# A change to a kernel

A Trainium2 kernel in raw Bass. Each change is traced through the code before it is run; then its result is given, and at the end why.

## The inputs

From the reference program:

~~~python
kernel_name = 'mk_seq_preln_d1_jaxref_r8_125f78'
~~~

The reference program's inputs, by name, type and shape:

~~~text
L0_attn_x: float32 [1, 2048, 128]
L0_attn_W_qkv: float32 [128, 3072]
L0_attn_b_qkv: float32 [3072]
L0_attn_W_out: float32 [1024, 128]
L0_attn_b_out: float32 [128]
L0_ffn_Wq: float32 [128, 128]
L0_ffn_bq: float32 [128]
L0_ffn_Wk: float32 [128, 128]
L0_ffn_bk: float32 [128]
L0_ffn_Wv: float32 [128, 128]
L0_ffn_bv: float32 [128]
L0_ffn_Wo: float32 [128, 128]
L0_ffn_bo: float32 [128]
L0_ffn_router_w: float32 [128, 1]
L0_ffn_router_b: float32 [1]
L0_ffn_W1: float32 [4, 128, 512]
L0_ffn_b1: float32 [4, 512]
L0_ffn_W2: float32 [4, 512, 128]
L0_ffn_b2: float32 [4, 128]
L0_ffn_ln1_g: float32 [128]
L0_ffn_ln1_b: float32 [128]
L0_ffn_ln2_g: float32 [128]
L0_ffn_ln2_b: float32 [128]
~~~

## The kernel

This version passes the check below. Parts that the changes do not touch are left out, as marked.

~~~python
from contextlib import ExitStack
import numpy as np
import concourse.bass as bass
from concourse import mybir
F32 = mybir.dt.float32
F32R = mybir.dt.float32r
I32 = mybir.dt.int32
ACT = mybir.ActivationFunctionType
ALU = mybir.AluOpType
AX = mybir.AxisListType
S = 2048
DM = 128
NT = S // 128
CW = 512
NC = S // CW
QT = CW // 128
EPS = 1e-5
# ... lines 18 to 28 stand in the diff
STEPS2 = NT
SCALE2 = D2 ** -0.5
VW = 16
MROW = 3 * D2
E, FF = 4, 512
FT = FF // 128
LOADS1 = 4
# ... lines 36 to 38 left out
COUPLES = [(q, kc) for kc in range(NC) for q in range(QT)]
EARLY1 = 6
def last_item1(k, j):
# ... lines 42 to 44 left out
    if j == 2 and k + 2 < CHUNKS1:
        return ("Q", k + 2)
    if j in (3, 6) and k // NC + 1 < PAIRS:
        half = 0 if j == 3 else 1
# ... lines 49 to 57 stand in the diff
        to, n = k + 1, EARLY1 + n
    else:
        to, n = k + 2, n - (len(COUPLES) - EARLY1)
    return (to, *COUPLES[n]) if to < CHUNKS1 else None
def start1():
    tiles = [[("couple", 0, q, kc) for q in range(QT)] for kc in range(NC)]
    early = [("couple", 1, *c) for c in COUPLES[:EARLY1]]
    return ([("T", c) for c in range(NC)] + [("Q", 0), ("K", 0, 0), ("V", 0, 0), ("V", 0, 1), ("K", 0, 1)] + tiles[0]
            + [("K", 0, 2)] + tiles[1] + [("K", 0, 3), ("V", 0, 2), ("V", 0, 3)] + tiles[2] + [("Q", 1)] + tiles[3]
            + [("rows",)] + early[:3] + [("fin", 0)] + early[3:])
def uses1():
    uses = []
    def use(it):
        if it[0] == "couple":
            uses.extend([("max", *it[1:], h) for h in range(2)])
        else:
            uses.append(it)
    for it in start1():
        use(it)
    for k in range(CHUNKS1):
        for j in range(STEPS1):
            for half in range(2):
# ... lines 80 to 93 stand in the diff
    q, kc = divmod((t + EARLY2) % STEPS2, NC)
    if to >= BLOCKS2:
        return [], []
    return [(to, h, q, kc) for h in (2, 3)], [(to, h, q, kc) for h in (0, 1)]
def experts(c):
    items = [("h", c, 0, f) for f in range(FT)]
# ... lines 100 to 104 left out
    return items
FF_STEPS = (2, 4, 5, 6, 7, 8, 9, 10, 11, 13, 14)
def items2(n, t):
# ... lines 108 to 115 stand in the diff
        items.append(("o", n - 1))
    if t == 4 and n + 2 < BLOCKS2:
        items.append(("Q2", n + 2))
    if t == MAX2_STEPS and n + 1 < BLOCKS2:
        items.append(("fin2", n + 1))
    if c > 0:
        if g == 0:
            items += {5: [("ot", c - 1)], 7: [("wo", c - 1)], 14: [("xt", c - 1)], 15: [("rk", c - 1)]}.get(t, [])
        elif t in FF_STEPS:
            k = FF_STEPS.index(t) + len(FF_STEPS) * (g - 1)
# ... lines 126 to 136 stand in the diff
def uses2():
    uses = start2()
# ... lines 139 to 144 left out
USES = uses1() + uses2()
# ... lines 146 to 148 left out
def build(nc, x, w_pairs, wout_pairs, bqk_pairs, bv_pairs, b_out, pos, wqk_groups, wv2, bqk_groups, bv2,
          parts, w_o, b_o, router_w, router_b, w1, b1, w2, b2, ln1_g, ln1_b, ln2_g, ln2_b, identity, out):
    ctx = ExitStack()
    with ctx:
        def sb(name, shape, dt=F32):
            return ctx.enter_context(nc.sbuf_tensor(name, shape, dt))
        def sem(name):
            return ctx.enter_context(nc.semaphore(name))
        k_all = sb("k_all", [128, 4, S], F32R)
        khi, klo = k_all[:, 0:2, :], k_all[:, 2:4, :]
        q_all = sb("q_all", [128, 2 * NC, CW], F32R)
        qhi, qlo = q_all[:, 0:NC, :], q_all[:, NC:2 * NC, :]
        mrow = sb("mrow", [128, 2, CW], F32R)
        onesw = sb("onesw", [128, 128], F32R)
        ones64 = sb("ones64", [128, 64])
        v1 = sb("v1", [128, 2, NT, 128])
        prob = sb("prob", [128, SLOTS1, 2, CW])
        accp = sb("accp", [128, 2, 2, CW])
        oraw = sb("oraw", [128, 2, CW])
        ssum = sb("ssum", [128, CW])
        rec = sb("rec", [128, CW])
        onorm = sb("onorm", [128, CW])
        kf = sb("kf", [128, CW])
# ... lines 172 to 175 left out
        v2 = v1[:].rearrange("p a t n -> p (a t n)").rearrange("p (t h n) -> p t h n", t=NT, h=H2)
        w1_sb = w_all[:].rearrange("p a n -> p (a n)")[:, 0:E * FF].rearrange("p (e n) -> p e n", e=E)
        o2 = accp[:].rearrange("p a b c -> p (a b c)").rearrange("p (t n) -> p t n", t=NT)
        rounded = sb("rounded", [128, CW], F32R)
# ... lines 180 to 182 left out
        xnt = sb("xnt", [128, S])
# ... lines 184 to 187 left out
        parts_sb = sb("parts_sb", [128, 2])
# ... lines 189 to 220 left out
        sc = [ctx.enter_context(nc.psum_tensor(f"scores{h}", [128, 2, CW], F32)) for h in range(2)]
        acc_o = ctx.enter_context(nc.psum_tensor("acc_o", [128, CW], F32))
        ring = [ctx.enter_context(nc.psum_tensor(f"ring{n}", [128, CW], F32)) for n in range(RING)]
        ld, pair0_dma, pairs_dma = sem("ld"), sem("pair0_dma"), sem("pairs_dma")
        full = [sem(f"full{b}") for b in range(RING)]
        free = [sem(f"free{b}") for b in range(RING)]
        tokens_ready = sem("tokens_ready")
        var_ready, std_ready = sem("var_ready"), sem("std_ready")
        dve_own = sem("dve_own")
        sc_ready = [sem(f"sc_ready{u}") for u in range(2)]
        exp_done, pv_done, o_copied = sem("exp_done"), sem("pv_done"), sem("o_copied")
        pool_acc, dve_acc = sem("pool_acc"), sem("dve_acc")
        rec_ready, onorm_ready, row_ready = sem("rec_ready"), sem("onorm_ready"), sem("row_ready")
        mx_ready, m_dma = sem("mx_ready"), sem("m_dma")
        qh_ready, kh_ready, kl_ready = sem("qh_ready"), sem("kh_ready"), sem("kl_ready")
# ... lines 236 to 242 stand in the diff
        mx2_ready, m2_dma = sem("mx2_ready"), sem("m2_dma")
        pool_own = sem("pool_own")
        stats3, stats4, rstd3, rstd4 = sem("stats3"), sem("stats4"), sem("rstd3"), sem("rstd4")
        x_ready, mask_ready, ff_ready = sem("x_ready"), sem("mask_ready"), sem("ff_ready")
        out_ready, out_dma = sem("out_ready"), [sem(f"out_dma{a}") for a in range(2)]
# ... lines 248 to 251 left out
        def wait_full(engine, key):
            engine.wait_ge(full[bank_of(key)], nth(key))
        def wait_free(engine, key):
            engine.wait_ge(free[bank_of(key)], nth(key))
# ... lines 256 to 261 left out
        def _(pe):
# ... lines 263 to 269 left out
            def half(h):
                return slice(64 * h, 64 * h + 64)
# ... lines 272 to 298 left out
            def rows2():
                pe.wait_ge(ld2, 16 * LOADS2)
                pe.wait_ge(ld3, 16 * LOADS3)
                bank = begin(("rows2",))
                end(nc.tensor.matmul(bank[:, 0:DM], bv2_sb[:, 0:1].to_broadcast([128, 128]), wo_sb[:], start=True, stop=True),
                    ("rows2",))
            def couple(k, q, kc):
                p, c = k // NC, k % NC
                pe.wait_ge(qh_ready, k + 1)
                pe.wait_ge(kh_ready, NC * p + kc + 1)
                for h in range(2):
                    bank = begin(("max", k, q, kc, h))
                    end(nc.tensor.matmul(bank[:], qhi[half(h), c, q * 128:(q + 1) * 128],
                                         khi[half(h), p % 2, kc * CW:(kc + 1) * CW], start=True, stop=True),
                        ("max", k, q, kc, h))
# ... lines 314 to 317 left out
            def scores(T):
# ... lines 319 to 335 left out
            def values(T):
                k, t = T // NT, T % NT
                p = k // NC
                pe.wait_ge(exp_done, T + 1)
                if t == 0 and k > 0:
                    pe.wait_ge(o_copied, k)
                if t % QT == 0:
                    wait_free(pe, ("V", p, t // QT))
                for h in range(2):
                    last = nc.tensor.matmul(acc_o[half(h), :], v1[:, p % 2, t, half(h)], prob[:, T % SLOTS1, h, :],
# ... lines 346 to 360 stand in the diff
            def item1(it):
                kind = it[0]
# ... lines 363 to 372 left out
                elif kind == "couple":
                    couple(*it[1:])
                elif kind == "fin":
# ... lines 376 to 415 stand in the diff
                pe.wait_ge(s_ready, c + 1)
                bank = begin(("T2", c))
# ... lines 418 to 420 left out
            def q2_proj(n):
                c, g = divmod(n, GROUPS)
                wait_free(pe, ("T2", c))
                bank = begin(("Q2", n))
                end(nc.tensor.matmul(bank[:], wqk_sb[:, g, 0:128], xnt[:, c * CW:(c + 1) * CW], start=True, stop=True), ("Q2", n))
            def k2_proj(g, b):
                wait_free(pe, ("T2", b))
# ... lines 428 to 430 left out
            def v2_proj(b):
                wait_free(pe, ("T2", b))
                bank = begin(("V2", b))
                for q in range(QT):
                    t = b * QT + q
                    last = nc.tensor.matmul(bank[:, q * 128:(q + 1) * 128], xnt[:, t * 128:(t + 1) * 128], wv2_sb[:],
                                            start=True, stop=True)
# ... lines 438 to 447 stand in the diff
                bank = begin(("fin2", n))
                end(nc.tensor.transpose(bank[0:16, 0:128], mx[:, 0:16], ident[:]), ("fin2", n))
            def scores2(T, u):
                n, t = divmod(T, STEPS2)
                if T > 0:
# ... lines 453 to 462 stand in the diff
                if n == 0 and t % QT == 0:
                    wait_free(pe, ("V2", t // QT))
                if t == 0:
# ... lines 466 to 472 stand in the diff
                        h = 2 * u + i
                        last = nc.tensor.matmul(acc_o[32 * h:32 * h + VW, :], v2[:, t, 4 * (n % GROUPS) + h, :],
# ... lines 475 to 482 left out
            def o_turn(c):
                wait_free(pe, ("o", GROUPS * c + GROUPS - 1))
# ... lines 485 to 514 left out
            def expert_out(c, e, q):
# ... lines 516 to 519 left out
                    last = nc.tensor.matmul(bank[:, 0:DM], hid[:, e % 2, f, q * 128:(q + 1) * 128], w2_sb[:, e, f, :],
                                            start=(f == 0), stop=(f == FT - 1))
# ... lines 522 to 528 stand in the diff
                elif kind == "K2":
                    k2_proj(*it[1:])
# ... lines 531 to 545 left out
                    router(it[1])
                elif kind == "h":
# ... lines 548 to 553 stand in the diff
            scores2(0, 0)
            scores2(0, 1)
# ... lines 556 to 569 left out
        def _(act):
            def deviation(n):
                act.wait_ge(var_ready, n)
                nc.scalar.activation(std[:], std[:], ACT.Sqrt).then_inc(std_ready, 1)
            def v_copy(p, b):
                wait_full(act, ("V", p, b))
                nc.scalar.activation(v1[:, p % 2, b * QT:(b + 1) * QT, :], ring[bank_of(("V", p, b))][:]
                                     .rearrange("p (t n) -> p t n", t=QT), ACT.Copy).then_inc(free[bank_of(("V", p, b))], 1)
            def sums_copy(k):
                wait_full(act, ("sums", k))
                if k > 0:
                    act.wait_ge(rec_ready, QT * k)
                nc.scalar.activation(ssum[:], ring[bank_of(("sums", k))][:], ACT.Copy).then_inc(free[bank_of(("sums", k))], 1)
            def exps(T):
                act.wait_ge(sc_ready[T % 2], 2 * (T // 2) + 2)
                if T >= SLOTS1:
                    old = T - SLOTS1
                    act.wait_ge(pv_done, old // 2 + 1)
                    if old % NT <= POOL_ADDS:
                        act.wait_ge(pool_acc, pool_adds(old))
                    else:
                        act.wait_ge(dve_acc, dve_adds(old))
                nc.scalar.activation(prob[:, T % SLOTS1, :, :], sc[T % 2][:, :, :], ACT.Exp, scale=SCALE1).then_inc(exp_done, 1)
            def copy_o1(k):
                act.wait_ge(pv_done, STEPS1 * (k + 1))
# ... lines 595 to 619 stand in the diff
                    act.wait_ge(pv2_done, T - 1)
                nc.scalar.activation(prob2[:, u, T % 2, :, :], sc[u][:, :, :], ACT.Exp, scale=SCALE2).then_inc(exp2_done[u], 1)
            def copy_o2(n):
# ... lines 623 to 625 left out
                nc.scalar.activation(oraw[:, n % 2, :], acc_o[:], ACT.Copy).then_inc(o2_copied, 1)
            def copy_side(key, to, bank):
                wait_full(act, key)
                nc.scalar.activation(to, bank, ACT.Copy).then_inc(free[bank_of(key)], 1)
            def item2(it):
                kind = it[0]
                bank = ring[bank_of(it)]
# ... lines 633 to 638 stand in the diff
                    copy_side(it, xnt[:, it[1] * CW:(it[1] + 1) * CW], bank[:])
                elif kind == "h":
                    c, e, f = it[1:]
                    wait_full(act, it)
                    if E * c + e >= 2:
# ... lines 644 to 649 stand in the diff
            exps2(0, 0)
            exps2(0, 1)
# ... lines 652 to 663 left out
        def _(pool):
            def split_keys(p, b):
                n = NC * p + b
                wait_free(pool, ("K", p, b))
                cols = slice(b * CW, (b + 1) * CW)
                nc.gpsimd.tensor_tensor(khi[:, p % 2, cols], kf[:], zero[:].to_broadcast([128, CW]), ALU.subtract).then_inc(kh_ready, 1)
                pool.wait_ge(kh_ready, n + 1)
                nc.gpsimd.tensor_tensor(klo[:, p % 2, cols], kf[:], khi[:, p % 2, cols].bitcast(F32),
                                        ALU.subtract).then_inc(kl_ready, 1)
            def add(T):
                k, t = T // NT, T % NT
                pool.wait_ge(exp_done, T + 1)
                if t == 1:
                    if k >= 2:
                        wait_full(pool, ("sums", k - 2))
                    nc.gpsimd.tensor_tensor(accp[:, k % 2], prob[:, (T - 1) % SLOTS1], prob[:, T % SLOTS1], ALU.add).then_inc(pool_acc, 1)
                else:
                    pool.wait_ge(pool_acc, pool_adds(T) - 1)
                    nc.gpsimd.tensor_tensor(accp[:, k % 2], accp[:, k % 2], prob[:, T % SLOTS1], ALU.add).then_inc(pool_acc, 1)
            def normalise(k):
                pool.wait_ge(o_copied, k + 1)
                pool.wait_ge(rec_ready, QT * (k + 1))
# ... lines 686 to 711 stand in the diff
                ins.then_inc(pool_own, 1)
                pool.wait_ge(pool_own, own[0])
# ... lines 714 to 717 left out
            def deviations(stage, c, measured, ready):
                v = lnv[:, NC * stage + c]
                pool.wait_ge(measured, c + 1)
                link(nc.gpsimd.tensor_scalar(v[:, 0, :], mv[:, c * QT:(c + 1) * QT, 1], EPS, None, ALU.add))
                link(nc.gpsimd.tensor_tensor(v[:, 1, :], v[:, 0, :], halves[:], ALU.pow))
                link(nc.gpsimd.tensor_tensor(v[:, 2, :], v[:, 1, :], v[:, 1, :], ALU.mult))
# ... lines 724 to 745 stand in the diff
                nc.gpsimd.tensor_tensor(tokens_of(s_sb, c), tokens_of(s_sb, c), all_tokens(0), ALU.add).then_inc(s_row, 1)
                nc.gpsimd.tensor_tensor(tokens_of(x1, c), tokens_of(x1, c), all_tokens(4), ALU.add).then_inc(x1b_ready, 1)
            def normalised3(c):
# ... lines 749 to 757 left out
                nc.gpsimd.tensor_tensor(tokens_of(s_sb, c), tokens_of(s_sb, c), all_tokens(2), ALU.add).then_inc(x_ready, 1)
# ... lines 759 to 771 left out
            def normalised4(c):
# ... lines 773 to 775 left out
                for q in range(QT):
                    t = c * QT + q
                    last = nc.gpsimd.tensor_scalar(ff[:, c % 2, q, :], ff[:, c % 2, q, :], mv[:, t, 0:1], v[:, 4, q:q + 1],
                                                   ALU.subtract, ALU.mult)
# ... lines 780 to 790 stand in the diff
            for n in range(BLOCKS2):
                c, g = divmod(n, GROUPS)
# ... lines 793 to 856 left out
        def _(dve):
            own = [0]
            def link(ins):
                own[0] += 1
                ins.then_inc(dve_own, 1)
                dve.wait_ge(dve_own, own[0])
# ... lines 863 to 884 left out
            def open_(key):
                wait_full(dve, key)
                return ring[bank_of(key)]
            def done(last, key):
                last.then_inc(free[bank_of(key)], 1)
            def tokens1(c):
                bank = open_(("T", c))
                done(nc.vector.tensor_copy(xnt[:, c * CW:(c + 1) * CW], bank[:]), ("T", c))
# ... lines 893 to 907 left out
            def couple(k, q, kc):
                for h in range(2):
                    bank = open_(("max", k, q, kc, h))
                    done(nc.vector.reduce_max(mxp1[k % 2][:, h * QT + q, kc:kc + 1], bank[:], AX.X), ("max", k, q, kc, h))
            def mred(k):
                q, kc = COUPLES[-1]
                for h in range(2):
                    wait_free(dve, ("max", k, q, kc, h))
                if k > 0:
                    wait_free(dve, ("fin", k - 1))
                nc.vector.reduce_max(mx[:, 0:8], mxp1[k % 2], AX.X).then_inc(mx_ready, 1)
# ... lines 919 to 923 left out
            def rows2():
                bank = open_(("rows2",))
                done(nc.vector.tensor_tensor(tail_rows[:, 0, :], tail_rows[:, 0, :], bank[:, 0:DM], ALU.add), ("rows2",))
            def rows1():
                bank = open_(("rows",))
                done(nc.vector.tensor_tensor(row_sb[:], row_sb[:], bank[:, 0:DM], ALU.add), ("rows",))
# ... lines 930 to 932 left out
            def add(T):
                k = T // NT
                dve.wait_ge(exp_done, T + 1)
                if T % NT == POOL_ADDS + 1:
                    dve.wait_ge(pool_acc, POOL_ADDS * (k + 1))
                else:
                    dve.wait_ge(dve_acc, dve_adds(T) - 1)
                nc.vector.tensor_tensor(accp[:, k % 2], accp[:, k % 2], prob[:, T % SLOTS1], ALU.add).then_inc(dve_acc, 1)
            def reciprocals(k, q):
                wait_free(dve, ("sums", k))
                if k > 0:
                    dve.wait_ge(onorm_ready, k)
                cols = slice(q * 128, (q + 1) * 128)
                nc.vector.reciprocal(rec[:, cols], ssum[:, cols]).then_inc(rec_ready, 1)
            def y(k):
                c = k % NC
                bank = open_(("y", k))
                if k >= NC:
                    wait_free(dve, ("y", k - NC))
                else:
                    dve.wait_ge(row_ready, 1)
                done(nc.vector.tensor_tensor(x1[:, c * QT:(c + 1) * QT, :], x1[:, c * QT:(c + 1) * QT, :],
                                             bank[:].rearrange("p (t n) -> p t n", t=QT), ALU.add), ("y", k))
            def item1(it):
# ... lines 957 to 975 left out
            dve.wait_ge(ld, 16 * LOADS1)
            norm(1, xn_tok, x1).then_inc(tokens_ready, 1)
# ... lines 978 to 1006 stand in the diff
                link(last)
                for q in range(QT):
# ... lines 1009 to 1014 left out
            def norm2(c):
                dve.wait_ge(rstd_ready, c + 1)
                for q in range(QT):
                    t = c * QT + q
                    last = nc.vector.tensor_scalar(s_sb[:, t, :], x1[:, t, :], mv[:, t, 0:1], lnv[:, c, 4, q:q + 1],
                                                   ALU.subtract, ALU.mult)
                last.then_inc(s_ready, 1)
# ... lines 1022 to 1041 stand in the diff
                done(nc.vector.reduce_max(mxp2[n % 2][:, h * QT + q, kc:kc + 1], bank[:], AX.X), key)
            def mred2(n):
                for x in ([("max2", *x) for couple2 in tiles2(n - 1, MAX2_STEPS - 1) for x in couple2] if n > 0 else
                          [("max2", 0, h, QT - 1, NC - 1) for h in (0, 1)]):
                    wait_free(dve, x)
                if n > 0:
                    wait_free(dve, ("fin2", n - 1))
                nc.vector.reduce_max(mx[:, 0:16], mxp2[n % 2], AX.X).then_inc(mx2_ready, 1)
            def fin2(n):
                if n > 0:
                    dve.wait_ge(m2_dma, 64 * n)
                else:
                    dve.wait_ge(m_dma, 32 * CHUNKS1)
                bank = open_(("fin2", n))
                done(nc.vector.tensor_scalar(m_rows[0:16, :], bank[0:16, 0:128], -1.0, None, ALU.mult), ("fin2", n))
            def o_rows(n):
                c, g = divmod(n, GROUPS)
                bank = open_(("o", n))
                rows = bank[:].rearrange("p (t h r) -> p t h r", t=QT, h=4)
# ... lines 1061 to 1080 left out
            def router(c):
                key, whole, quarter, tmp = (keys[:, r, c * QT:(c + 1) * QT] for r in range(4))
# ... lines 1083 to 1105 left out
            def normalised3(c):
# ... lines 1107 to 1113 left out
                nc.vector.tensor_tensor(chunk_of(s_sb, c), chunk_of(s_sb, c), all_tokens2(2), ALU.add).then_inc(x_ready, 1)
            def normalised4(c):
# ... lines 1116 to 1122 left out
                link(last)
                link(nc.vector.tensor_tensor(ff[:, c % 2], ff[:, c % 2], all_tokens2(3), ALU.mult))
# ... lines 1125 to 1131 stand in the diff
                elif kind == "K2":
                    plus_bias(it, bqk_sb[:, it[1], 1:2])
# ... lines 1134 to 1140 left out
                    o_proj(it[1])
                elif kind == "rk":
# ... lines 1143 to 1156 stand in the diff
                    if t == MAX2_STEPS and n + 1 < BLOCKS2:
                        mred2(n + 1)
# ... lines 1159 to 1182 left out
def kernel(**inputs):
# ... lines 1184 to 1195 left out
    def thrice(cols, one):
        c = cols.reshape(-1, GROUPS, 4, D2)
        rows = np.zeros((c.shape[0], GROUPS, 4, 32), f)
        for n in range(3):
            rows[..., n * D2:(n + 1) * D2] = c
        rows[..., MROW] = one
# ... lines 1202 to 1219 left out
~~~

## The check

Each version is built for the chip and then run in the instruction-level simulator with its race detector on. The run must end, and the outputs must be finite and agree with the reference within bounds. A version can fail by a data race, a semaphore race, a deadlock, NaN or inf, wrong values, a read of memory that it has not written, or a refusal by the build. The simulator fills memory that was never written with NaN and refuses most reads of bytes that still belong to an earlier tile.

## Change 1, to the kernel above

~~~diff
--- before.py
+++ after.py
@@ -18,11 +18,14 @@
 H1, D1 = 16, 64
 PAIRS = H1 // 2
 CHUNKS1 = PAIRS * NC
+LAST1 = CHUNKS1 - 1
 STEPS1 = NT // 2
 SCALE1 = D1 ** -0.5
 SLOTS1 = 8
 POOL_ADDS = 11
 DVE_ADDS = 4
+LAST_POOL_ADDS = 7
+LAST_DVE_ADDS = 7
 H2, D2 = 16, 8
 GROUPS = H2 // 4
 BLOCKS2 = NC * GROUPS
@@ -49,9 +52,27 @@
         return ("K", k // NC + 1, 2 * c + half) if c < 2 else ("V", k // NC + 1, 2 * (c - 2) + half)
     if j == 5 and k + 1 < CHUNKS1:
         return ("fin", k + 1)
-    if j == 7 and k > 0:
+    if j == (7 if k < LAST1 else 4) and k > 0:
         return ("y", k - 1)
     return None
+def recip_quarters(k, j):
+    if k < LAST1:
+        return [j - 2] if 2 <= j < 2 + QT else []
+    return {2: [0, 1], 3: [2, 3]}.get(j, [])
+LATE1 = {(2, 0): [("rows2",)],
+         (CHUNKS1 - 2, 3): [("T2", 0)], (CHUNKS1 - 2, 4): [("K2", 0, 0)], (CHUNKS1 - 2, 5): [("Q2", 0)],
+         (CHUNKS1 - 2, 6): [("K2", 1, 0)],
+         (CHUNKS1 - 1, 0): [("Q2", 1)], (CHUNKS1 - 1, 2): [("V2", 0)], (CHUNKS1 - 1, 3): [("T2", 1)],
+         (CHUNKS1 - 1, 4): [("K2", 0, 1)], (CHUNKS1 - 1, 5): [("K2", 1, 1), ("V2", 1)], (CHUNKS1 - 1, 6): [("T2", 2)],
+         (CHUNKS1 - 1, 7): [("K2", 0, 2), ("K2", 1, 2)]}
+def tiles_late1(k, j, half):
+    if k < LAST1:
+        return []
+    tiles = [("max2", 0, h, q, kc) for kc in range(2) for q in range(QT) for h in (2, 3, 0, 1)]
+    n = 2 * j + half
+    if n < 8:
+        return tiles[2 * n:2 * n + 2]
+    return tiles[16 + 4 * (n - 11):16 + 4 * (n - 10)] if 11 <= n < 15 else []
 def couple1(k, j, half):
     n = 2 * j + half
     if n < len(COUPLES) - EARLY1:
@@ -80,14 +101,15 @@
                 cp = couple1(k, j, half)
                 if cp:
                     use(("couple", *cp))
+                uses += tiles_late1(k, j, half)
             it = last_item1(k, j)
             if it:
                 use(it)
-    use(("sums", CHUNKS1 - 1))
-    use(("y", CHUNKS1 - 1))
-    use(("rows2",))
+            uses += LATE1.get((k, j), [])
     return uses
 MAX2_STEPS = 12
+KEYS2 = (0, 2, 1, 3)
+SPLIT_BY_DVE = [("K2", 0, 3)]
 EARLY2 = STEPS2 - MAX2_STEPS
 def tiles2(n, t):
     to = n + 1 if t < MAX2_STEPS else n + 2
@@ -108,8 +130,8 @@
     c, g = divmod(n, GROUPS)
     items = []
     if n < 2:
-        if n == 0 and t in (1, 3, 6):
-            items.append(("V2", {1: 1, 3: 2, 6: 3}[t]))
+        if n == 0 and t in (3, 6):
+            items.append(("V2", {3: 2, 6: 3}[t]))
         if t in (5, 7, 8, 9):
             items.append(("K2", n + 2, (5, 7, 8, 9).index(t)))
     if t == 1 and n > 0:
@@ -126,11 +148,11 @@
             items += experts(c - 1)[k:k + 1]
     return items
 def start2():
-    early = [("max2", n, h, q, kc) for n, q in ((1, 0),) for kc in range(NC) for h in (2, 3, 0, 1)]
-    tiles = [[("max2", 0, h, q, kc) for q in range(QT) for h in (2, 3, 0, 1)] for kc in range(NC)]
-    return ([("T2", c) for c in range(NC)] + [("K2", 0, 0), ("Q2", 0), ("K2", 0, 1), ("V2", 0)] + tiles[0] + [("K2", 0, 2)]
-            + tiles[1] + [("K2", 0, 3), ("Q2", 1)] + tiles[2][:8] + [("K2", 1, 0), ("K2", 1, 1)] + tiles[2][8:]
-            + [("K2", 1, 2)] + tiles[3][:8] + [("K2", 1, 3)] + tiles[3][8:] + early[:4] + [("fin2", 0)] + early[4:])
+    def tiles(kc):
+        return [("max2", 0, h, q, kc) for q in range(QT) for h in (2, 3, 0, 1)]
+    early = [("max2", 1, h, 0, kc) for kc in range(NC) for h in (2, 3, 0, 1)]
+    return ([("sums", LAST1)] + tiles(2)[:6] + [("y", LAST1)] + tiles(2)[6:] + [("T2", 3), ("K2", 0, 3)] + early[:4]
+            + tiles(3) + early[4:8] + [("fin2", 0), ("K2", 1, 3)] + early[8:])
 def end2():
     c = NC - 1
     return [("o", BLOCKS2 - 1), ("ot", c), ("wo", c), ("xt", c), ("rk", c)] + experts(c)
@@ -236,7 +258,8 @@
         blank = sem("blank")
         ld2, w1_ld, ld3 = sem("ld2"), sem("w1_ld"), sem("ld3")
         stats2, rstd_ready, s_ready, x1b_ready, s_row = sem("stats2"), sem("rstd_ready"), sem("s_ready"), sem("x1b_ready"), sem("s_row")
-        v2_ones, k2_ready, q2_ready, rounded_ready = sem("v2_ones"), sem("k2_ready"), sem("q2_ready"), sem("rounded_ready")
+        v2_ones, q2_ready, rounded_ready = sem("v2_ones"), sem("q2_ready"), sem("rounded_ready")
+        k2_ready = [sem(f"k2_ready{g}") for g in range(GROUPS)]
         sc2_ready = [sem(f"sc2_ready{u}") for u in range(2)]
         exp2_done = [sem(f"exp2_done{u}") for u in range(2)]
         pv2_done, o2_copied, rs2_ready = sem("pv2_done"), sem("o2_copied"), sem("rs2_ready")
@@ -346,15 +369,19 @@
                                             start=(t == 0), stop=(t == NT - 1))
                 return last
             def sums(k):
-                pe.wait_ge(dve_acc, DVE_ADDS * (k + 1))
+                pe.wait_ge(dve_acc, DVE_ADDS * (k + 1) if k < LAST1 else DVE_ADDS * k + LAST_DVE_ADDS)
                 bank = begin(("sums", k))
+                if k == LAST1:
+                    pe.wait_ge(pool_acc, POOL_ADDS * k + LAST_POOL_ADDS)
+                    for h in range(2):
+                        nc.tensor.matmul(bank[half(h), :], ones64[:], accp[:, 1 - k % 2, h, :], start=True, stop=False)
                 for h in range(2):
-                    last = nc.tensor.matmul(bank[half(h), :], ones64[:], accp[:, k % 2, h, :], start=True, stop=True)
+                    last = nc.tensor.matmul(bank[half(h), :], ones64[:], accp[:, k % 2, h, :], start=(k < LAST1), stop=True)
                 end(last, ("sums", k))
             def y(k):
-                pe.wait_ge(onorm_ready, k + 1)
                 bank = begin(("y", k))
                 for q in range(QT):
+                    pe.wait_ge(onorm_ready, k + 1 if k < LAST1 else k + 1 + q)
                     last = nc.tensor.matmul(bank[:, q * 128:(q + 1) * 128], onorm[:, q * 128:(q + 1) * 128],
                                             wout_sb[:, k // NC, :], start=True, stop=True)
                 end(last, ("y", k))
@@ -376,40 +403,8 @@
                     fin(it[1])
                 elif kind == "sums":
                     sums(it[1])
-                elif kind == "rows2":
-                    rows2()
                 else:
                     y(it[1])
-            pe.wait_ge(ld, 16 * LOADS1)
-            pe.wait_ge(tokens_ready, 1)
-            for it in start1():
-                if it == ("Q", 0):
-                    for c in range(NC):
-                        wait_free(pe, ("T", c))
-                    pe.wait_ge(pair0_dma, 16 * 2)
-                elif it == ("rows",):
-                    pe.wait_ge(pairs_dma, 16 * 3)
-                item1(it)
-            pe.wait_ge(blank, 4)
-            scores(0)
-            scores(1)
-            for k in range(CHUNKS1):
-                for j in range(STEPS1):
-                    for n in range(2):
-                        T = NT * k + 2 * (j + 1) + n
-                        if T < NT * CHUNKS1:
-                            scores(T)
-                        cp = couple1(k, j, n)
-                        if cp:
-                            couple(*cp)
-                    values(NT * k + 2 * j)
-                    values(NT * k + 2 * j + 1).then_inc(pv_done, 1)
-                    it = last_item1(k, j)
-                    if it:
-                        item1(it)
-            sums(CHUNKS1 - 1)
-            y(CHUNKS1 - 1)
-            rows2()
             def quarter(h):
                 return slice(32 * h, 32 * h + 32)
             def tokens2(c):
@@ -438,10 +433,10 @@
                 end(last, ("V2", b))
             def max2(n, h, q, kc):
                 pe.wait_ge(q2_ready, n + 1)
-                pe.wait_ge(k2_ready, NC * (n % GROUPS) + kc + 1)
+                pe.wait_ge(k2_ready[n % GROUPS], kc + 1)
                 bank = begin(("max2", n, h, q, kc))
                 end(nc.tensor.matmul(bank[:], q_all[quarter(h), n % 4, q * 128:(q + 1) * 128],
-                                     k_all[quarter(h), n % GROUPS, kc * CW:(kc + 1) * CW], start=True, stop=True),
+                                     k_all[quarter(h), KEYS2[n % GROUPS], kc * CW:(kc + 1) * CW], start=True, stop=True),
                     ("max2", n, h, q, kc))
             def fin2(n):
                 pe.wait_ge(mx2_ready, n + 1)
@@ -453,10 +448,10 @@
                     pe.wait_ge(exp2_done[u], T)
                 if t == 0:
                     pe.wait_ge(m2_dma, 64 * (n + 1))
-                    pe.wait_ge(k2_ready, NC * (n % GROUPS + 1))
+                    pe.wait_ge(k2_ready[n % GROUPS], NC)
                 for i in range(2):
                     h = 2 * u + i
-                    nc.tensor.matmul(sc[u][:, i, :], k_all[quarter(h), n % GROUPS, t * 128:(t + 1) * 128],
+                    nc.tensor.matmul(sc[u][:, i, :], k_all[quarter(h), KEYS2[n % GROUPS], t * 128:(t + 1) * 128],
                                      q_all[quarter(h), n % 4, :], start=True, stop=True).then_inc(sc2_ready[u], 1)
             def values2(T):
                 n, t = divmod(T, STEPS2)
@@ -466,7 +461,7 @@
                     if n > 0:
                         pe.wait_ge(o2_copied, n)
                     else:
-                        pe.wait_ge(v2_ones, 1)
+                        pe.wait_ge(v2_ones, 2)
                 for u in range(2):
                     pe.wait_ge(exp2_done[u], T + 1)
                     for i in range(2):
@@ -522,7 +517,13 @@
                 end(last, ("yo", c, e, q))
             def item2(it):
                 kind = it[0]
-                if kind == "T2":
+                if kind == "rows2":
+                    rows2()
+                elif kind == "sums":
+                    sums(it[1])
+                elif kind == "y":
+                    y(it[1])
+                elif kind == "T2":
                     tokens2(it[1])
                 elif kind == "Q2":
                     q2_proj(it[1])
@@ -548,6 +549,37 @@
                     hidden(*it[1:])
                 else:
                     expert_out(*it[1:])
+            pe.wait_ge(ld, 16 * LOADS1)
+            pe.wait_ge(tokens_ready, 1)
+            for it in start1():
+                if it == ("Q", 0):
+                    for c in range(NC):
+                        wait_free(pe, ("T", c))
+                    pe.wait_ge(pair0_dma, 16 * 2)
+                elif it == ("rows",):
+                    pe.wait_ge(pairs_dma, 16 * 3)
+                item1(it)
+            pe.wait_ge(blank, 4)
+            scores(0)
+            scores(1)
+            for k in range(CHUNKS1):
+                for j in range(STEPS1):
+                    for n in range(2):
+                        T = NT * k + 2 * (j + 1) + n
+                        if T < NT * CHUNKS1:
+                            scores(T)
+                        cp = couple1(k, j, n)
+                        if cp:
+                            couple(*cp)
+                        for it in tiles_late1(k, j, n):
+                            item2(it)
+                    values(NT * k + 2 * j)
+                    values(NT * k + 2 * j + 1).then_inc(pv_done, 1)
+                    it = last_item1(k, j)
+                    if it:
+                        item1(it)
+                    for it in LATE1.get((k, j), []):
+                        item2(it)
             for it in start2():
                 item2(it)
             pe.wait_ge(o_copied, CHUNKS1)
@@ -595,25 +627,6 @@
                 if k > 0:
                     act.wait_ge(onorm_ready, k)
                 nc.scalar.activation(oraw[:, 0, :], acc_o[:], ACT.Copy).then_inc(o_copied, 1)
-            deviation(1)
-            for it in start1():
-                if it[0] == "V":
-                    v_copy(*it[1:])
-            exps(0)
-            exps(1)
-            for k in range(CHUNKS1):
-                for j in range(STEPS1):
-                    for n in range(2):
-                        T = NT * k + 2 * (j + 1) + n
-                        if T < NT * CHUNKS1:
-                            exps(T)
-                    it = last_item1(k, j)
-                    if it and it[0] == "V":
-                        v_copy(*it[1:])
-                    elif it and it[0] == "sums":
-                        sums_copy(it[1])
-                copy_o1(k)
-            sums_copy(CHUNKS1 - 1)
             def exps2(T, u):
                 act.wait_ge(sc2_ready[u], 2 * (T + 1))
                 if T >= 2:
@@ -633,6 +646,8 @@
                 if kind == "V2":
                     b = it[1]
                     copy_side(it, v2[:, b * QT:(b + 1) * QT, :, 0:D2], bank[:].rearrange("p (t h n) -> p t h n", t=QT, h=H2))
+                elif it == ("T2", NC - 1):
+                    copy_side(it, xnt[:, it[1] * CW:(it[1] + 1) * CW], bank[:])
                 elif kind == "ot":
                     copy_side(it, ot[:, it[1] % 2, :], bank[:])
                 elif kind == "xt":
@@ -644,6 +659,26 @@
                         wait_full(act, ("yo", *divmod(E * c + e - 2, E), QT - 1))
                     nc.scalar.activation(hid[:, e % 2, f, :], bank[:], ACT.Relu,
                                          bias=b1_sb[:, e * FT + f:e * FT + f + 1]).then_inc(free[bank_of(it)], 1)
+            deviation(1)
+            for it in start1():
+                if it[0] == "V":
+                    v_copy(*it[1:])
+            exps(0)
+            exps(1)
+            for k in range(CHUNKS1):
+                for j in range(STEPS1):
+                    for n in range(2):
+                        T = NT * k + 2 * (j + 1) + n
+                        if T < NT * CHUNKS1:
+                            exps(T)
+                    it = last_item1(k, j)
+                    if it and it[0] == "V":
+                        v_copy(*it[1:])
+                    elif it and it[0] == "sums":
+                        sums_copy(it[1])
+                    for it in LATE1.get((k, j), []):
+                        item2(it)
+                copy_o1(k)
             act.wait_ge(ld3, 16 * LOADS3)
             for it in start2():
                 item2(it)
@@ -686,26 +721,6 @@
                 if k > 0:
                     wait_full(pool, ("y", k - 1))
                 nc.gpsimd.tensor_tensor(onorm[:], oraw[:, 0, :], rec[:], ALU.mult).then_inc(onorm_ready, 1)
-            nc.gpsimd.memset(mrow[:].rearrange("p a n -> p (a n)").bitcast(F32), 0.0).then_inc(blank, 1)
-            nc.gpsimd.memset(onesw[:].bitcast(F32), 0.0).then_inc(blank, 1)
-            pool.wait_ge(blank, 2)
-            for h in range(2):
-                nc.gpsimd.memset(onesw[64 * h:64 * h + 1, :].bitcast(F32), 1.0).then_inc(blank, 1)
-                pool.wait_ge(blank, 3 + h)
-            for b in range(NC):
-                split_keys(0, b)
-            for k in range(CHUNKS1):
-                for t in range(1, POOL_ADDS + 1):
-                    add(NT * k + t)
-                    if t == 9 and k > 0:
-                        normalise(k - 1)
-                    if t == 8 and last_item1(k, 3) and last_item1(k, 3)[0] == "K":
-                        split_keys(*last_item1(k, 3)[1:])
-                if last_item1(k, 6) and last_item1(k, 6)[0] == "K":
-                    split_keys(*last_item1(k, 6)[1:])
-            normalise(CHUNKS1 - 1)
-            pool.wait_ge(pv_done, STEPS1 * CHUNKS1)
-            nc.gpsimd.memset(v2[:, :, :, D2:D2 + 1].rearrange("p t h n -> p (t h) n"), 1.0).then_inc(v2_ones, 1)
             own = [0]
             def link(ins):
                 own[0] += 1
@@ -724,22 +739,21 @@
                 link(nc.gpsimd.tensor_tensor(v[:, 2, :], v[:, 2, :], v[:, 0, :], ALU.mult))
                 link(nc.gpsimd.tensor_scalar(v[:, 3, :], v[:, 2, :], -0.5, 1.5, ALU.mult, ALU.add))
                 nc.gpsimd.tensor_tensor(v[:, 4, :], v[:, 1, :], v[:, 3, :], ALU.mult).then_inc(ready, 1)
-            def split2(key, to, part, n, ready, count):
+            def split2(key, to, part, n, ready):
                 wait_free(pool, key)
                 if n > 0:
                     pool.wait_ge(rounded_ready, n)
                 nc.gpsimd.tensor_scalar(rounded[:], kf[:], parts_sb[:, part:part + 1], None, ALU.mult).then_inc(rounded_ready, 1)
                 pool.wait_ge(rounded_ready, n + 1)
                 nc.gpsimd.tensor_tensor(to, kf[:], rounded[:].bitcast(F32), ALU.subtract).then_inc(ready, 1)
-            splits = [0]
+            order2 = [it for it in USES if it[0] in ("K2", "Q2") and it not in SPLIT_BY_DVE]
             def split_of(it):
-                n = splits[0]
-                splits[0] += 1
+                n = order2.index(it)
                 if it[0] == "K2":
                     g, b = it[1:]
-                    split2(it, k_all[:, g, b * CW:(b + 1) * CW], 1, n, k2_ready, NC * g + b)
+                    split2(it, k_all[:, KEYS2[g], b * CW:(b + 1) * CW], 1, n, k2_ready[g])
                 else:
-                    split2(it, q_all[:, it[1] % 4, :], 0, n, q2_ready, it[1])
+                    split2(it, q_all[:, it[1] % 4, :], 0, n, q2_ready)
             def rows_added(c):
                 wait_full(pool, ("T2", c))
                 wait_free(pool, ("rows2",))
@@ -780,11 +794,48 @@
                 link(last)
                 link(nc.gpsimd.tensor_tensor(ff[:, c % 2], ff[:, c % 2], all_tokens(3), ALU.mult))
                 nc.gpsimd.tensor_tensor(ff[:, c % 2], ff[:, c % 2], tokens_of(x1, c), ALU.add).then_inc(out_ready, 1)
-            for c in range(NC):
-                deviations(0, c, stats2, rstd_ready)
-            pool.wait_ge(kl_ready, NC * PAIRS)
+            nc.gpsimd.memset(mrow[:].rearrange("p a n -> p (a n)").bitcast(F32), 0.0).then_inc(blank, 1)
+            nc.gpsimd.memset(onesw[:].bitcast(F32), 0.0).then_inc(blank, 1)
+            pool.wait_ge(blank, 2)
+            for h in range(2):
+                nc.gpsimd.memset(onesw[64 * h:64 * h + 1, :].bitcast(F32), 1.0).then_inc(blank, 1)
+                pool.wait_ge(blank, 3 + h)
+            for b in range(NC):
+                split_keys(0, b)
+            def late(k, j):
+                for it in LATE1.get((k, j), []):
+                    if it[0] in ("K2", "Q2"):
+                        split_of(it)
+            for k in range(CHUNKS1):
+                if k == CHUNKS1 - 2:
+                    pool.wait_ge(pv_done, STEPS1 * (CHUNKS1 - NC))
+                    nc.gpsimd.memset(v2[:, 0:NT // 2, :, D2:D2 + 1].rearrange("p t h n -> p (t h) n"), 1.0).then_inc(v2_ones, 1)
+                for t in range(1, (POOL_ADDS if k < LAST1 else LAST_POOL_ADDS) + 1):
+                    add(NT * k + t)
+                    if t == 2 and k >= CHUNKS1 - 2:
+                        deviations(0, k - CHUNKS1 + 2, stats2, rstd_ready)
+                    if t == 4 and k == LAST1:
+                        late(k, 0)
+                    if t == (9 if k < LAST1 else 6) and k > 0:
+                        normalise(k - 1)
+                    if t == 8 and last_item1(k, 3) and last_item1(k, 3)[0] == "K":
+                        split_keys(*last_item1(k, 3)[1:])
+                    if t == 10 and k == CHUNKS1 - 2:
+                        late(k, 4)
+                if last_item1(k, 6) and last_item1(k, 6)[0] == "K":
+                    split_keys(*last_item1(k, 6)[1:])
+                if k == CHUNKS1 - 2:
+                    late(k, 5)
+                    late(k, 6)
+            late(LAST1, 4)
+            deviations(0, 2, stats2, rstd_ready)
+            late(LAST1, 5)
+            late(LAST1, 7)
+            pool.wait_ge(pv_done, STEPS1 * CHUNKS1)
+            nc.gpsimd.memset(v2[:, NT // 2:NT, :, D2:D2 + 1].rearrange("p t h n -> p (t h) n"), 1.0).then_inc(v2_ones, 1)
+            deviations(0, 3, stats2, rstd_ready)
             for it in start2():
-                if it[0] in ("K2", "Q2"):
+                if it[0] == "K2" and it not in SPLIT_BY_DVE:
                     split_of(it)
             for c in range(NC):
                 rows_added(c)
@@ -978,29 +1029,6 @@
             dve.wait_ge(pair0_dma, 32)
             for it in start1():
                 item1(it)
-            for k in range(CHUNKS1):
-                for j in range(STEPS1):
-                    if j == STEPS1 - 3 and k + 1 < CHUNKS1:
-                        mred(k + 1)
-                    for n in range(2):
-                        cp = couple1(k, j, n)
-                        if j == 0 and k > 0:
-                            add(NT * k - 2 + n)
-                        elif j == STEPS1 - 1:
-                            add(NT * k + NT - 4 + n)
-                        if cp:
-                            couple(*cp)
-                    if 2 <= j < 2 + QT and k > 0:
-                        reciprocals(k - 1, j - 2)
-                    it = last_item1(k, j)
-                    if it:
-                        item1(it)
-            add(NT * CHUNKS1 - 2)
-            add(NT * CHUNKS1 - 1)
-            for q in range(QT):
-                reciprocals(CHUNKS1 - 1, q)
-            y(CHUNKS1 - 1)
-            rows2()
             def tile_stats(c, src):
                 for q in range(QT):
                     last = nc.vector.bn_stats(stats[:, c * QT + q, :], src[:, q, :])
@@ -1022,20 +1050,23 @@
             def tokens2(c):
                 bank = open_(("T2", c))
                 done(nc.vector.tensor_copy(xnt[:, c * CW:(c + 1) * CW], bank[:]), ("T2", c))
-            splits = [0]
             def plus_bias(key, bias):
-                n = splits[0]
-                splits[0] += 1
+                n = order2.index(key)
                 bank = open_(key)
-                k_splits, q_splits = splits_before[n]
-                if k_splits > 0:
-                    dve.wait_ge(k2_ready, k_splits)
-                if q_splits > 0:
-                    dve.wait_ge(q2_ready, q_splits)
+                if n > 0:
+                    before = order2[n - 1]
+                    if before[0] == "K2":
+                        dve.wait_ge(k2_ready[before[1]], before[2] + 1)
+                    else:
+                        dve.wait_ge(q2_ready, before[1] + 1)
                 done(nc.vector.tensor_scalar(kf[:], bank[:], bias, None, ALU.add), key)
+                if key in SPLIT_BY_DVE:
+                    g, b = key[1:]
+                    wait_free(dve, key)
+                    link(nc.vector.tensor_scalar(rounded[:], kf[:], parts_sb[:, 1:2], None, ALU.mult))
+                    nc.vector.tensor_tensor(k_all[:, KEYS2[g], b * CW:(b + 1) * CW], kf[:], rounded[:].bitcast(F32),
+                                            ALU.subtract).then_inc(k2_ready[g], 1)
             order2 = [it for it in USES if it[0] in ("K2", "Q2")]
-            splits_before = [(sum(x[0] == "K2" for x in order2[:n]), sum(x[0] == "Q2" for x in order2[:n]))
-                             for n in range(len(order2))]
             def max2(n, h, q, kc):
                 key = ("max2", n, h, q, kc)
                 bank = open_(key)
@@ -1125,7 +1156,11 @@
                 nc.vector.tensor_tensor(ff[:, c % 2], ff[:, c % 2], chunk_of(x1, c), ALU.add).then_inc(out_ready, 1)
             def item2(it):
                 kind = it[0]
-                if kind == "T2":
+                if kind == "rows2":
+                    rows2()
+                elif kind == "y":
+                    y(it[1])
+                elif kind == "T2" and it[1] < NC - 1:
                     tokens2(it[1])
                 elif kind == "Q2":
                     plus_bias(it, bqk_sb[:, it[1] % GROUPS, 0:1])
@@ -1143,14 +1178,72 @@
                     router(it[1])
                 elif kind == "yo":
                     expert_out(*it[1:])
-            for c in range(NC):
+            def stats_of(c):
                 wait_free(dve, ("y", CHUNKS1 - NC + c))
                 tile_stats(c, chunk_of(x1, c)).then_inc(stats2, 1)
-            for c in range(NC):
-                norm2(c)
+            def add_apart(T):
+                dve.wait_ge(exp_done, T + 1)
+                if T % NT == LAST_POOL_ADDS + 2:
+                    wait_full(dve, ("sums", LAST1 - 1))
+                    nc.vector.tensor_tensor(accp[:, 1 - LAST1 % 2], prob[:, (T - 1) % SLOTS1], prob[:, T % SLOTS1], ALU.add).then_inc(dve_acc, 1)
+                else:
+                    dve.wait_ge(dve_acc, DVE_ADDS * LAST1 + T % NT - LAST_POOL_ADDS - 2)
+                    nc.vector.tensor_tensor(accp[:, 1 - LAST1 % 2], accp[:, 1 - LAST1 % 2], prob[:, T % SLOTS1], ALU.add).then_inc(dve_acc, 1)
+            for k in range(CHUNKS1):
+                for j in range(STEPS1):
+                    if j == STEPS1 - 3 and k + 1 < CHUNKS1:
+                        mred(k + 1)
+                    for n in range(2):
+                        cp = couple1(k, j, n)
+                        if j == 0 and k > 0:
+                            add(NT * k - 2 + n)
+                        elif j == STEPS1 - 1 and k < LAST1:
+                            add(NT * k + NT - 4 + n)
+                        if cp:
+                            couple(*cp)
+                        for it in tiles_late1(k, j, n):
+                            item2(it)
+                    if j == 0 and k >= CHUNKS1 - 2:
+                        stats_of(k - CHUNKS1 + 2)
+                    if k > 0:
+                        for q in recip_quarters(k, j):
+                            reciprocals(k - 1, q)
+                    if j == 2 and k >= CHUNKS1 - 2:
+                        norm2(k - CHUNKS1 + 2)
+                    it = last_item1(k, j)
+                    if it:
+                        item1(it)
+                    if k == LAST1:
+                        if j == 4:
+                            stats_of(2)
+                        if j >= 4:
+                            if j > 4:
+                                add_apart(NT * k + 2 * j)
+                            add_apart(NT * k + 2 * j + 1)
+                        if j == 5:
+                            norm2(2)
+                    for it in LATE1.get((k, j), []):
+                        item2(it)
+            dve.wait_ge(o_copied, CHUNKS1)
+            dve.wait_ge(onorm_ready, LAST1)
+            wait_full(dve, ("y", LAST1 - 1))
+            bank = open_(("sums", LAST1))
+            for q in range(QT):
+                cols = slice(q * 128, (q + 1) * 128)
+                last = nc.vector.reciprocal(rec[:, cols], bank[:, cols])
+                if q == QT - 1:
+                    done(last, ("sums", LAST1))
+                    wait_free(dve, ("sums", LAST1))
+                else:
+                    link(last)
+                nc.vector.tensor_tensor(onorm[:, cols], oraw[:, 0, cols], rec[:, cols], ALU.mult).then_inc(onorm_ready, 1)
             for it in start2():
                 if it == ("fin2", 0):
                     mred2(0)
+                elif it == ("max2", 0, 2, 2, 2):
+                    stats_of(3)
+                elif it == ("T2", 3):
+                    norm2(3)
                 item2(it)
             for n in range(BLOCKS2):
                 for t in range(STEPS2):
~~~

### Trace

1. Hunks in order.
- Constants: LAST1 = 31, LAST_POOL_ADDS = 7, LAST_DVE_ADDS = 7.
- `last_item1` puts y(30) at (31,4). `recip_quarters`, `LATE1` and `tiles_late1` are new.
- `uses1` and `start2` reorder the ring banks. KEYS2 = (0,2,1,3). SPLIT_BY_DVE holds K2(0,3).
- V2(1) leaves block 0. `k2_ready` becomes four semaphores.
- PE: `sums` and `y` for chunk 31, key indices, `v2_ones` 2, loops moved.
- Act: loop moved, `sums_copy(31)` dropped, T2(3) copied by Act.
- Pool: memset of v2 split in two, splits and deviations moved early, the `kl_ready` wait dropped.
- DVE: a split, statistics, `add_apart`, and reciprocals straight from PSUM.

2. Do bank uses match the issue order? `uses1` appends couple, `tiles_late1`, last item, `LATE1`; PE issues couple, `tiles_late1`, values, last item, `LATE1`. `start2()` is iterated directly. In chunk 31 n = 0..7 gives tiles 0..15, and n = 11..14 gives 16..31, so kc 0 and 1 are complete. kc 2 and 3 come in `start2`. Block 1 keeps its four q = 0 groups.

3. k_all overlap. khi is slots 0,1 and klo slots 2,3. Pair 7 uses 1 and 3; pair 6 used 0 and 2, last read in chunk 27. K2(0,·) goes to slot 0 and K2(1,·) to slot 2, from (30,4). K2(2,·) and K2(3,·) go to 1 and 3 only in blocks 0 and 1. Both readers use `KEYS2[n % GROUPS]`. Q2(0) and Q2(1) overwrite the qhi of chunks 28 and 29 after those ended. The dropped `kl_ready` wait is replaced by the chain PE project, DVE bias, Pool split.

4. xnt. T2(0) overwrites columns 0..511 at (30,3). The last stage-1 projection is Q(31), at (29,2), earlier on PE than the transpose whose full count DVE awaits. That is ordered.

5. v1/v2. v2 holds 256 elements per t, so t 0..7 is exactly v1[:,0]. The first memset waits `pv_done` 8·28 = 224, which ends pair 6. V2(0), V2(1) write t 0..7 in chunk 31. The second half is cleared after 256, and V2(2), V2(3) are projected after all stage-1 values. Copies write columns 0..7 and memsets column 8, so they are disjoint. PE waits `v2_ones` 2.

6. Chunk 31 sums. Pool t = 1..7 covers prob 0..7 in accp[:,1]. `add_apart` starts at t 9 (prob 8 + 9) in accp[:,0], after `wait_full(dve, ("sums", LAST1 - 1))`. It then does 10..15 with waits 124+1..124+6, seven increments, to 131. PE waits 4·31+7 = 131 and 11·31+7 = 348. The first two matmuls start halves 0-63 and 64-127, different quadrants, so neither clears the other's bits; the last two add. Exps in chunk 31 with t ≥ 8 wait on old t 0..7, all Pool adds, so the smaller Pool count never starves them.

7. Last normalisation. Dropping `sums_copy(31)` removes Act's wait; does anything depend on it? Act's stage-2 exps wait `sc2_ready`, from PE after sums(31), hence after every add that reads prob. DVE waits `o_copied` 32, `onorm_ready` 31 (Pool's readers of rec and oraw finished) and full of y(30) (onorm free). Each reciprocal is followed by `link`, or by `wait_free` for the last, before the multiply. The Trainium skill's VectorE page says same-engine program order does not protect a read after write; these waits do. Increments 32..35 match PE's `k + 1 + q`. Act's oraw write in block 0 follows y(31) through PE.

8. Split ordering. order2: K00, Q0, K10, Q1, K01, K11, K02, K12, K03, K13. Pool does the same without K03, so K13 has n = 8, after eight roundings. DVE before K03 waits `k2_ready[1]` 3, so Pool's read of kf and `rounded` is over. It then waits its own free count and links the rounding. K13's bias waits `k2_ready[0]` 4, so Pool cannot rewrite `rounded` too soon. Could Pool's and DVE's increments of `k2_ready[0]` swap? Pool's third precedes K12's completion, which DVE awaited; that also closes the semaphore race.

9. Deadlock, chunk 30. PSUM has 8 banks; sc takes 4 and acc_o 1, so at most 3 ring banks. stats(0) at j 0 needs y(28), freed at (29,7). Pool deviates at t 2, norm2(0) at j 2, T2(0) at j 3. Pool's normalise(29) at t 9 needs DVE reciprocals at j 5, which precede DVE's Q2(0) bias that waits for the K00 split at Pool t 10. No cycle. K10's bias needs Q0's split after Pool t 11; exp 11 comes from scores issued at j 4.

10. Deadlock, chunk 31. stats(1) needs y(29) from (30,7). Deviations follow Pool t 2, and norm2(1) is at j 2. Q1's split after t 4 needs DVE's (31,0) bias. Reciprocals are done at j 3, normalise(30) after t 6, PE y(30) at j 4. stats(2) follows y(30) on DVE. Tiles with kc 1 at (31,5) need K01, split by `late(LAST1, 4)` after Pool add 7. norm2(2) needs deviations(2), next on Pool, with `stats2` 3 already given. add_apart(14), (15) need exps whose scores issue at j 6. PE's sums(31) follows; DVE reaches `open_` after its K12 bias.

11. Start of stage 2. `("max2", 0, 2, 2, 2)` is tile index 8 of kc 2, after y at position 6, so stats(3) finds y(31) freed. Pool's deviations(3) then release norm2(3) just before T2(3). Act copies T2(3), and DVE skips it through `it[1] < NC - 1`. K03 waits that free count. tiles(3) need `k2_ready[0]` 4, early kc 3 needs `k2_ready[1]` 4, and K13 precedes it. mred2(0) waits the last two tiles (h 0,1 at q 3, kc 3) before PE's fin2(0).

12. rows2 now sits at (2,0) and waits ld2 and ld3. The loads' issuing lines are left out, as are the homes of s_sb, lnv, mxp2 and prob2 and the position of the `sums` item. If ld3 depended on late progress there would be a hang, but no printed line shows that. Its w1 counterpart, which aliases w_all, has a separate `w1_ld`.

13. New operands: DVE reads PSUM through one input of `reciprocal`; the new tensor_scalar and subtract use SBUF operands starting at partition 0. Names are defined before the moved loops run: `order2` and `item2` precede the DVE loop, and `order2` precedes Pool's.

14. Nothing followed here reaches a failure. The riskiest access is DVE's rewriting of kf and `rounded` for K2(0,3), closed by `dve.wait_ge(k2_ready[before[1]], before[2] + 1)`. Remaining doubt rests on unseen aliases and load order. The forecast is that the version passes.

Verdict before the run: it passes the check (chance of passing: 82 in 100).

### Result

The version passed the check. It also gave the right result on a Trainium2 chip.

## Why change 1 passed

A near version failed with a data race:

~~~text
RaceCondition: Single-core race (core 0)
WRITE(k_all) without proper synchronization with prior op READ(k_all) which is PE instruction #6585, but this WRITE is only synchronized with PE instructions through #6568.
Prior Instruction I-10410 :  PE Matmult wait:S[free2]>=414 out=[dt.float32@ring2_set:[[512, 128], [1, 512]]] in=[dt.float32r@k_all_set+524800:[[8192, 32], [1, 512]], dt.float32r@q_all_set+262144:[[4096, 32], [1, 128]]] start_tensor_calc=True stop_tensor_calc=True tile_size=(32, 128) tile_position=(64, 0)  update:S[full2]++1
[cut]
~~~

From that version to this one (the hunks that bear on the fault; 4 others are left out):

~~~diff
--- before.py
+++ after.py
@@ -259,5 +259,6 @@
         ld2, w1_ld, ld3 = sem("ld2"), sem("w1_ld"), sem("ld3")
         stats2, rstd_ready, s_ready, x1b_ready, s_row = sem("stats2"), sem("rstd_ready"), sem("s_ready"), sem("x1b_ready"), sem("s_row")
-        v2_ones, k2_ready, q2_ready, rounded_ready = sem("v2_ones"), sem("k2_ready"), sem("q2_ready"), sem("rounded_ready")
+        v2_ones, q2_ready, rounded_ready = sem("v2_ones"), sem("q2_ready"), sem("rounded_ready")
+        k2_ready = [sem(f"k2_ready{g}") for g in range(GROUPS)]
         sc2_ready = [sem(f"sc2_ready{u}") for u in range(2)]
         exp2_done = [sem(f"exp2_done{u}") for u in range(2)]
@@ -433,5 +434,5 @@
             def max2(n, h, q, kc):
                 pe.wait_ge(q2_ready, n + 1)
-                pe.wait_ge(k2_ready, NC * (n % GROUPS) + kc + 1)
+                pe.wait_ge(k2_ready[n % GROUPS], kc + 1)
                 bank = begin(("max2", n, h, q, kc))
                 end(nc.tensor.matmul(bank[:], q_all[quarter(h), n % 4, q * 128:(q + 1) * 128],
@@ -751,7 +752,7 @@
                 if it[0] == "K2":
                     g, b = it[1:]
-                    split2(it, k_all[:, KEYS2[g], b * CW:(b + 1) * CW], 1, n, k2_ready, NC * g + b)
+                    split2(it, k_all[:, KEYS2[g], b * CW:(b + 1) * CW], 1, n, k2_ready[g])
                 else:
-                    split2(it, q_all[:, it[1] % 4, :], 0, n, q2_ready, it[1])
+                    split2(it, q_all[:, it[1] % 4, :], 0, n, q2_ready)
             def rows_added(c):
                 wait_full(pool, ("T2", c))
@@ -828,6 +829,6 @@
                     late(k, 6)
             late(LAST1, 4)
+            deviations(0, 2, stats2, rstd_ready)
             late(LAST1, 5)
-            deviations(0, 2, stats2, rstd_ready)
             late(LAST1, 7)
             pool.wait_ge(pv_done, STEPS1 * CHUNKS1)
~~~

The easiest place to break is the new split order. K2 splits of groups 0 and 1 now run g 0, g 1, g 0, g 1 and so on, so here `max2` counts within its own group: `pe.wait_ge(k2_ready[n % GROUPS], kc + 1)`, fed by `k2_ready[g]`.

The near version kept one counter and `NC * (n % GROUPS) + kc + 1`. For group 0, kc 1 that is 2, which K2(0,0) and K2(1,0) already supply; K2(0,1) need not be written. The message names that read: row length is 4·2048 = 8192, and 524800 = 64·8192 + 512, so partition 64, key slot 0, column 512. The q operand, 262144 = 64·4096, is slot 0, column 0. This is `max2(0, 2, 0, 1)`, the first kc 1 tile. The unsynchronised write is likely the K2(0,1) split. With a counter per group, value 2 in group 0 means K2(0,1) is done. The rule comes from the code's waits, and the race from the message.

The near version also ran `late(LAST1, 5)` before `deviations(0, 2, ...)`. Pool would await the K2(1,1) bias, which DVE issues after `norm2(2)`, which awaits those deviations: a cycle by the code, not run, since the race stopped first.

The trace in hindsight. The forecast was right. Steps 8, 10 and 11 decided it: they follow the split order, give kc 1 its need for K2(0,1), and tie the later tiles to `k2_ready[0]` 4 and `k2_ready[1]` 4. Step 10 also closes the cycle with "norm2(2) needs deviations(2), next on Pool". The trace never says why one shared counter with the old thresholds would fail, and step 14 ranks kf and `rounded` as riskiest instead of the key read. Step 12 rests on left-out lines (the loads, unseen aliases, the `sums` position); the simulator run settles those doubts for the checker, and the separate chip run gave the right result.

To carry over. When a change interleaves producers that share one counting semaphore, recount every consumer's threshold against the new order, and check for each queue that a moved wait does not precede the work which its producer needs.
